# A change to a kernel

A Trainium2 kernel in raw Bass. Each change is traced through the code before it is run; then its result is given, and at the end why.

## The inputs

From the reference program:

~~~python
kernel_name = 'mk_cond_resid_d1_seqx_r4_b29770'
_drawn_inputs = setup_inputs
def setup_inputs(seed: int=0):
    np.random.seed(seed)
    _w = jnp.asarray
    def _rec_inputs():
        import jax
        import jax.numpy as jnp
        _rk = jax.random.key(seed)
        x = -0.000125 + 0.9999 * jax.random.normal(jax.random.fold_in(_rk, 1), (8, 256, 256), jnp.float32)
        _lenS = 256 - jax.random.randint(jax.random.fold_in(_rk, 7), (8,), 0, max(1, 256 // 4) + 1, jnp.int32)
        _lenS2 = 256 - jax.random.randint(jax.random.fold_in(_rk, 8), (8,), 0, max(1, 256 // 4) + 1, jnp.int32)
        cond_1024 = -0.00493535 + 1.00056 * jax.random.normal(jax.random.fold_in(_rk, 11), (8, 256), jnp.float32)
        return (x, cond_1024)
    x, cond_1024 = _rec_inputs()
    def _L0_cond_setup():
        import jax, jax.numpy as jnp
        import numpy as np
        def _lstm(x, h0, Wx, Wh, b):
            H = h0.shape[1]
            xW = jnp.einsum('ntd,dk->ntk', x, Wx) + b
            c0 = jnp.zeros_like(h0)
            def step(carry, xw_t):
                prev_h, prev_c = carry
                a = xw_t + prev_h @ Wh
                i = jax.nn.sigmoid(a[:, :H])
                f = jax.nn.sigmoid(a[:, H:2 * H])
                o = jax.nn.sigmoid(a[:, 2 * H:3 * H])
                g = jnp.tanh(a[:, 3 * H:])
                next_c = f * prev_c + i * g
                next_h = o * jnp.tanh(next_c)
                return ((next_h, next_c), next_h)
            _, hs = jax.lax.scan(step, (h0, c0), jnp.swapaxes(xW, 0, 1))
            return jnp.swapaxes(hs, 0, 1)
        key = jax.random.key(seed)
        k_x, k_h0, k_wx, k_wh = jax.random.split(key, 4)
        N, T, D, H = (64, 128, 256, 256)
        x = jax.random.normal(k_x, (N, T, D), dtype=jnp.float32)
        h0 = jax.random.normal(k_h0, (N, H), dtype=jnp.float32)
        Wx = jax.random.normal(k_wx, (D, 4 * H), dtype=jnp.float32) / jnp.sqrt(jnp.float32(D))
        Wh = jax.random.normal(k_wh, (H, 4 * H), dtype=jnp.float32) / jnp.sqrt(jnp.float32(H))
        b = jnp.zeros((4 * H,), dtype=jnp.float32)
        return {'x': x, 'h0': h0, 'Wx': Wx, 'Wh': Wh, 'b': b}
    _L0_cond_all = _L0_cond_setup()
    _L0_cond_in = {k: v for k, v in _L0_cond_all.items() if k in ('Wx', 'Wh', 'b')}
    del _L0_cond_all
    return {'x': x, 'cond_1024': cond_1024, 'L0_cond_Wx': _L0_cond_in['Wx'], 'L0_cond_Wh': _L0_cond_in['Wh'], 'L0_cond_b': _L0_cond_in['b']}
def setup_inputs(seed=0):
    import zlib
    import numpy as np
    out = dict(_drawn_inputs(seed))
    spreads = {'L0_cond_b': (0.0, 0.1)}
    factors = {'cond_1024': 4.727}
    for name, (base, spread) in spreads.items():
        noise = np.random.default_rng([zlib.crc32(name.encode()), seed]).standard_normal(out[name].shape)
        drawn = base * np.exp(spread * noise) if base else spread * noise
        out[name] = jnp.asarray(drawn.astype(out[name].dtype))
    for name, factor in factors.items():
        out[name] = (out[name] * factor).astype(out[name].dtype)
    return out
~~~

## The kernel

This version passes the check below.

~~~python
from contextlib import ExitStack
import concourse.bass as bass
from concourse import mybir
F32 = mybir.dt.float32
ALU = mybir.AluOpType
ACT = mybir.ActivationFunctionType
def lstm_residual_kernel(nc, x, cond, Wx, Wh, b, out):
    N, T, D = x.shape
    HID = cond.shape[1]
    P = 128
    U = 32
    NJ = P // U
    NC = HID // P
    NM = 4 * NC
    I, F, O, G = range(4)
    BLOCK = P // N
    NBLK = T // BLOCK
    BODY = 4
    NBODY = T // BODY
    QUAD = BODY * N
    PER = BLOCK // BODY
    W = QUAD
    LEAD = 2
    FIRST = BLOCK + LEAD
    BANKS = 6
    STEP = 2 * BANKS * N
    assert D == HID and NC == 2 and T % BLOCK == 0
    PLACE = {(F, 0): 0, (I, 0): 2, (G, 0): 3, (F, 1): 4, (I, 1): 6, (G, 1): 7, (O, 0): 8, (O, 1): 10}
    GAIN = {I: 1.0, F: 1.0, O: 1.0, G: 2.0}
    H_AT = NC * P
    H0_AT = NC * FIRST * N
    B_AT = H0_AT + NC * N
    x_steps = x.rearrange("n t d -> t n d")
    out_steps = out.rearrange("n t d -> t n d")
    with ExitStack() as ctx:
        def sb(name, shape, dt=F32):
            return ctx.enter_context(nc.sbuf_tensor(name, shape, dt))
        def pb(name):
            return ctx.enter_context(nc.psum_tensor(name, [P, 512], F32))
        def sem(name):
            return ctx.enter_context(nc.semaphore(name))
        wx = sb("wx", [P, NC, 4 * HID])
        wh = sb("wh", [P, NC, 4 * HID])
        wx_piece = [sb(f"wx_piece{s}", [P, P]) for s in range(BODY)]
        b_in = sb("b_in", [NM, P])
        bias = sb("bias", [P, NM])
        ident = sb("ident", [P, P])
        cond_in = sb("cond_in", [N, HID])
        x_first = sb("x_first", [P, D])
        x_lead = sb("x_lead", [LEAD * N, D])
        x_rows = sb("x_rows", [P, D])
        xT_first = sb("xT_first", [P, NC, FIRST * N])
        x_quad = sb("x_quad", [QUAD, D])
        xT = sb("xT", [P, NC, P])
        xT_next = sb("xT_next", [P, NC, P])
        signal = sb("signal", [1, T])
        xproj_lead = sb("xproj_lead", [P, LEAD, STEP])
        xproj = [sb(f"xproj{i}", [P, BLOCK, STEP]) for i in range(2)]
        y = sb("y", [QUAD, NBODY, D])
        h = sb("h", [P, NC, BODY, N])
        f_gate = sb("f_gate", [P, NC, N])
        o_gate = sb("o_gate", [P, NC, N])
        scan = sb("scan", [P, NC, 2, 3 * N])
        states = sb("states", [P, NC, 3 * N])
        tanh_c = sb("tanh_c", [P, NC, N])
        gates_ps = ctx.enter_context(nc.psum_tensor("gates_ps", [P, BANKS, 512], F32))
        proj_ps = pb("proj_ps")
        turn_ps = pb("turn_ps")
        def preact(t, bank, count):
            at = N * ((t - 1) % BODY)
            return gates_ps[:, bank, 0:2 * W].rearrange("p (g w) -> p g w", w=W)[:, 0:count, at:at + N]
        def scan_by(c):
            return scan[:, c, 0, :].rearrange("p (n e) -> p e n", e=3)
        def scan_add(c):
            return scan[:, c, 1, :].rearrange("p (n e) -> p e n", e=3)
        def i_and_g(c):
            flat = scan[:, c, :, :].rearrange("p k e -> p (k e)")
            return flat[:, 2:2 + 2 * (3 * N - 2)].rearrange("p (g e) -> p g e", g=2)[:, :, 0:3 * N - 2:3]
        def c_of(c):
            return states[:, c, :].rearrange("p (n e) -> p e n", e=3)[:, 2, :]
        def projected(t):
            if t < LEAD:
                return xproj_lead[:, t, :]
            return xproj[(t - LEAD) // BLOCK % 2][:, (t - LEAD) % BLOCK, :]
        wx_loaded = [sem(f"wx_loaded{c}") for c in range(NC)]
        wh_loaded = sem("wh_loaded")
        b_loaded = sem("b_loaded")
        cond_loaded = sem("cond_loaded")
        x_first_loaded = sem("x_first_loaded")
        x_rows_loaded = sem("x_rows_loaded")
        x_quad_loaded = sem("x_quad_loaded")
        y_loaded = [sem(f"y_loaded{i}") for i in range(4)]
        piece_loaded = [sem(f"piece_loaded{s}") for s in range(BODY)]
        y_stored = sem("y_stored")
        ident_set = sem("ident_set")
        zeros_set = sem("zeros_set")
        bias_set = sem("bias_set")
        wh_scaled = sem("wh_scaled")
        x_turned = sem("x_turned")
        xT_first_set = sem("xT_first_set")
        x_copied = sem("x_copied")
        piece_go = sem("piece_go")
        piece_done = sem("piece_done")
        xproj_ready = sem("xproj_ready")
        seeded = sem("seeded")
        f_done = [sem(f"f_done{c}") for c in range(NC)]
        ig_done = [sem(f"ig_done{c}") for c in range(NC)]
        o_done = [sem(f"o_done{c}") for c in range(NC)]
        f_ready = [sem(f"f_ready{c}") for c in range(NC)]
        scan_ready = [sem(f"scan_ready{c}") for c in range(NC)]
        c_ready = [sem(f"c_ready{c}") for c in range(NC)]
        factors_ready = [sem(f"factors_ready{c}") for c in range(NC)]
        h_ready = [sem(f"h_ready{c}") for c in range(NC)]
        h_turned = sem("h_turned")
        y_ready = sem("y_ready")
        block = ctx.enter_context(nc.Block())
        @block.sync
        def _(sp):
            def load_quad(g):
                t0 = FIRST + BLOCK + BODY * g
                t0, t1 = (t0, min(t0 + BODY, T)) if t0 < T else (T - BODY, T)
                sp.dma_start(x_quad[0:(t1 - t0) * N, :], x_steps[t0:t1]).then_inc(x_quad_loaded, 16)
            def load_y(w):
                sp.dma_start(y[:, w, :], x_steps[BODY * w:BODY * (w + 1)]).then_inc(y_loaded[w % 4], 16)
            def store_y(w):
                sp.wait_ge(y_ready, w + 1)
                sp.dma_start(out_steps[BODY * w:BODY * (w + 1)], y[:, w, :]).then_inc(y_stored, 16)
            def load_piece(i):
                m, c = divmod(i % (NM * NC), NC)
                sp.dma_start(wx_piece[i % BODY][:, :], Wx[P * c:P * (c + 1), P * m:P * (m + 1)]
                             ).then_inc(piece_loaded[i % BODY], 16)
            sp.dma_start(x_first[:, :], x_steps[0:BLOCK]).then_inc(x_first_loaded, 16)
            sp.dma_start(x_lead[:, :], x_steps[BLOCK:FIRST]).then_inc(x_first_loaded, 16)
            sp.dma_start(cond_in[:, :], cond[:, :]).then_inc(cond_loaded, 16)
            sp.dma_start(b_in[:, :], b.rearrange("(m p) -> m p", p=P)).then_inc(b_loaded, 16)
            sp.dma_start(wh[:, 1, :], Wh[P:2 * P, :]).then_inc(wh_loaded, 16)
            sp.dma_start(x_rows[:, :], x_steps[FIRST:FIRST + BLOCK]).then_inc(x_rows_loaded, 16)
            for i in range(BODY):
                load_piece(i)
            load_quad(0)
            load_y(0)
            load_y(1)
            for w in range(NBODY):
                for s in range(BODY):
                    t = BODY * w + s
                    if t + BODY < T:
                        sp.wait_ge(piece_done, NM + t + 1)
                        load_piece(t + BODY)
                    if s == 0 and w + 2 < NBODY:
                        load_y(w + 2)
                    if s == 2 and w > 0:
                        store_y(w - 1)
                    if s == 2 and w + 1 < NBODY:
                        sp.wait_ge(x_turned, w + 3)
                        load_quad(w + 1)
            store_y(NBODY - 1)
            sp.wait_ge(y_stored, 16 * NBODY)
        @block.gpsimd
        def _(pool):
            nc.gpsimd.memset(ident[:, :], 0.0).then_inc(ident_set, 1)
            pool.wait_ge(ident_set, 1)
            nc.gpsimd.affine_select(out=ident[:, :], in_=ident[:, :], compare_op=ALU.not_equal, fill=1.0,
                                    base=0, pattern=[[-1, P]], channel_multiplier=1).then_inc(ident_set, 1)
            for w in range(NBODY):
                for s in range(BODY):
                    t = BODY * w + s
                    if s == 2:
                        pool.wait_ge(x_quad_loaded, 16 * (w + 1))
                        if w > 0:
                            pool.wait_ge(y_ready, w)
                    if t % NC == 0:
                        pool.wait_ge(xproj_ready, BLOCK + t)
                    pool.wait_ge(piece_loaded[s], 16 * (w + 1))
                    if t % BLOCK == 0:
                        pool.wait_ge(x_copied, t + 1)
                    if t % BLOCK == 0 and t > 0:
                        pool.wait_ge(piece_done, NM + t)
                        nc.gpsimd.tensor_copy(xT[:, :, :], xT_next[:, :, :]).then_inc(piece_go, 1)
                    else:
                        nc.gpsimd.memset(signal[:, t:t + 1], 0.0).then_inc(piece_go, 1)
        @block.scalar
        def _(act):
            for c in range(NC):
                act.dma_start(wx[:, c, :], Wx[P * c:P * (c + 1), :]).then_inc(wx_loaded[c], 16)
            act.dma_start(wh[:, 0, :], Wh[0:P, :]).then_inc(wh_loaded, 16)
            def seed(t, banks):
                if t < LEAD:
                    act.wait_ge(xproj_ready, BLOCK)
                elif (t - LEAD) % BLOCK == 0:
                    act.wait_ge(xproj_ready, BLOCK * ((t - LEAD) // BLOCK + 1))
                at = N * ((t - 1) % BODY)
                places = projected(t).rearrange("p (r g n) -> p r g n", g=2, n=N)
                return nc.scalar.copy(gates_ps[:, banks, 0:2 * W].rearrange("p r (g w) -> p r g w", w=W)[:, :, :, at:at + N],
                                      places[:, banks, :, :])
            def copy_quad(w):
                act.wait_ge(x_turned, w + 3)
                nc.scalar.copy(xT_next[:, :, QUAD * (w % PER):QUAD * (w % PER + 1)],
                               turn_ps[:, 0:NC * QUAD].rearrange("p (c r) -> p c r", c=NC)).then_inc(x_copied, BODY)
            early, late = slice(0, 3), slice(3, BANKS)
            def forget(t, c):
                act.wait_ge(f_done[c], t + 1)
                nc.scalar.activation(f_gate[:, c:c + 1, :], preact(t, 2 * c, 1), ACT.Sigmoid).then_inc(f_ready[c], 1)
            def enter(t, c):
                act.wait_ge(ig_done[c], t + 1)
                nc.scalar.activation(i_and_g(c), preact(t, 2 * c + 1, 2), ACT.Sigmoid).then_inc(scan_ready[c], 1)
            def output(t, c):
                act.wait_ge(o_done[c], t + 1)
                return nc.scalar.activation(o_gate[:, c:c + 1, :], preact(t, 4 + c, 1), ACT.Sigmoid)
            def cell(t, c):
                act.wait_ge(c_ready[c], t + 1)
                return nc.scalar.activation(tanh_c[:, c, :], c_of(c), ACT.Tanh)
            seed(0, early)
            seed(0, late).then_inc(seeded, 1)
            for t in range(T):
                if t % BODY == BODY - 1:
                    copy_quad(t // BODY)
                forget(t, 0)
                enter(t, 0)
                forget(t, 1)
                if t + 1 < T:
                    seed(t + 1, early)
                enter(t, 1)
                cell(t, 0)
                output(t, 0).then_inc(factors_ready[0], 1)
                output(t, 1)
                cell(t, 1).then_inc(factors_ready[1], 1)
                if t + 1 < T:
                    seed(t + 1, late).then_inc(seeded, 1)
        @block.vector
        def _(dve):
            def copy_proj(count, m, to, steps, ps, start):
                q, c = divmod(m, NC)
                at = N * PLACE[q, c]
                dve.wait_ge(piece_done, count)
                return nc.vector.tensor_scalar(to[:, 0:steps, at:at + N],
                                               ps[:, start * N:(start + steps) * N].rearrange("p (t n) -> p t n", n=N),
                                               GAIN[q], bias[:, m:m + 1], ALU.mult, ALU.add)
            def add_x(w):
                dve.wait_ge(y_loaded[w % 4], 16 * (w // 4 + 1))
                dve.wait_ge(h_turned, w + 2)
                nc.vector.tensor_tensor(y[:, w, :], turn_ps[0:QUAD, H_AT:H_AT + D], y[:, w, :], ALU.add).then_inc(y_ready, 1)
            def step(t):
                def keep(c):
                    dve.wait_ge(f_ready[c], t + 1)
                    nc.vector.tensor_tensor(scan_add(c)[:, 2, :], f_gate[:, c, :], c_of(c), ALU.mult).then_inc(scan_ready[c], 1)
                def new_c(c):
                    dve.wait_ge(scan_ready[c], 2 * (t + 1))
                    nc.vector.tensor_tensor_scan(states[:, c, :], scan[:, c, 0, :], scan[:, c, 1, :], 0.0, ALU.mult, ALU.add
                                                 ).then_inc(c_ready[c], 1)
                def hidden(c):
                    dve.wait_ge(factors_ready[c], t + 1)
                    nc.vector.tensor_tensor(h[:, c, t % BODY, :], o_gate[:, c, :], tanh_c[:, c, :], ALU.mult
                                            ).then_inc(h_ready[c], 1)
                keep(0)
                new_c(0)
                keep(1)
                new_c(1)
                hidden(0)
                hidden(1)
            nc.vector.memset(states[:, :, :], 0.0).then_inc(zeros_set, 1)
            for c in range(NC):
                nc.vector.memset(scan_by(c)[:, 0, :], 0.0).then_inc(zeros_set, 1)
                nc.vector.memset(scan_by(c)[:, 1, :], 2.0).then_inc(zeros_set, 1)
                nc.vector.memset(scan_add(c)[:, 1, :], -1.0).then_inc(zeros_set, 1)
            nc.vector.memset(h[:, :, 0:BODY - 1, :], 0.0).then_inc(zeros_set, 1)
            for tile in (xproj_lead, *xproj):
                nc.vector.memset(tile[:, :, :], 0.0).then_inc(zeros_set, 1)
            dve.wait_ge(x_turned, 1)
            nc.vector.tensor_copy(xT_first[:, :, :].rearrange("p c r -> p (c r)"), turn_ps[:, 0:H0_AT]
                                  ).then_inc(xT_first_set, 1)
            nc.vector.tensor_scalar(bias[:, 0:NC * G], turn_ps[:, B_AT:B_AT + NC * G], GAIN[I], None, ALU.mult
                                    ).then_inc(bias_set, 1)
            nc.vector.tensor_scalar(bias[:, NC * G:NM], turn_ps[:, B_AT + NC * G:B_AT + NM], GAIN[G], None, ALU.mult
                                    ).then_inc(bias_set, 1)
            for c in range(NC):
                nc.vector.tensor_scalar(h[:, c, BODY - 1, :], turn_ps[:, H0_AT + N * c:H0_AT + N * (c + 1)], 1.0, None,
                                        ALU.mult).then_inc(h_ready[c], 1)
            dve.wait_ge(bias_set, 2)
            dve.wait_ge(zeros_set, 11)
            first_ps = [proj_ps, *(gates_ps[:, i, :] for i in range(BANKS)), turn_ps]
            for m in range(NM):
                copy_proj(m + 1, m, xproj_lead, LEAD, first_ps[m], 0)
                copy_proj(m + 1, m, xproj[0], BLOCK, first_ps[m], LEAD).then_inc(xproj_ready, NC)
            dve.wait_ge(wh_loaded, 16 * NC)
            nc.vector.tensor_scalar(wh[:, :, G * HID:4 * HID], wh[:, :, G * HID:4 * HID], 2.0, None, ALU.mult
                                    ).then_inc(wh_scaled, 1)
            dve.wait_ge(x_turned, 2)
            nc.vector.tensor_copy(xT[:, :, :].rearrange("p c r -> p (c r)"), turn_ps[:, 0:NC * P]).then_inc(x_copied, 1)
            for k in range(NBLK):
                for s in range(BLOCK):
                    step(BLOCK * k + s)
                    if s % NC == NC - 1:
                        m = s // NC
                        copy_proj(NM + BLOCK * k + s + 1, m, xproj[(k + 1) % 2], BLOCK, proj_ps, 0).then_inc(xproj_ready, NC)
                    if s % BODY == 0 and (k or s):
                        add_x(PER * k + s // BODY - 1)
            add_x(NBODY - 1)
        @block.tensor
        def _(pe):
            def turn_x():
                for c in range(NC):
                    last = nc.tensor.transpose(turn_ps[:, P * c:P * (c + 1)], x_rows[:, P * c:P * (c + 1)], ident[:, :])
                last.then_inc(x_turned, 1)
            def turn_quad():
                for c in range(NC):
                    last = nc.tensor.transpose(turn_ps[:, QUAD * c:QUAD * (c + 1)], x_quad[:, P * c:P * (c + 1)],
                                               ident[0:QUAD, 0:QUAD])
                last.then_inc(x_turned, 1)
            def turn_h(c):
                return nc.tensor.transpose(turn_ps[0:QUAD, H_AT + P * c:H_AT + P * (c + 1)],
                                           h[:, c, :, :].rearrange("p t n -> p (t n)"), ident[:, :])
            def recur(c, q, to, z0=0, z1=BODY, cols=U):
                bank, at = PLACE[q, to] // 2, W * (PLACE[q, to] % 2) + N * z0
                for j in range(P // cols):
                    col = HID * q + P * to + cols * j
                    last = nc.tensor.matmul(gates_ps[cols * j:cols * (j + 1), bank, at:at + N * (z1 - z0)],
                                            wh[:, c, col:col + cols], h[:, c, z0:z1, :].rearrange("p t n -> p (t n)"),
                                            start=False, stop=(c == NC - 1), skip_group_check=True)
                return last
            def step(t, s):
                z = (s - 1) % BODY
                one = (z, z + 1)
                pe.wait_ge(h_ready[0], t + (s + 1))
                for q in (F, I, G):
                    recur(0, q, 0)
                recur(0, F, 1)
                pe.wait_ge(h_ready[1], t + (s + 1))
                recur(1, F, 0, *one).then_inc(f_done[0], 1)
                recur(1, I, 0, *one)
                recur(1, G, 0, *one).then_inc(ig_done[0], 1)
                recur(1, F, 1).then_inc(f_done[1], 1)
                pe.wait_ge(seeded, t + (s + 1))
                for q in (I, G):
                    recur(0, q, 1)
                recur(1, I, 1, *one)
                recur(1, G, 1, *one).then_inc(ig_done[1], 1)
                if s == 0:
                    turn_h(0)
                for c in range(NC):
                    last = recur(c, O, 0)
                last.then_inc(o_done[0], 1)
                if s == 0:
                    turn_h(1).then_inc(h_turned, 1)
                recur(0, O, 1, *((1, BODY) if s == 0 else (0, s)))
                recur(1, O, 1).then_inc(o_done[1], 1)
                c = s % NC
                pe.wait_ge(piece_go, t + (s + 1))
                last = nc.tensor.matmul(proj_ps[:, 0:P], wx_piece[s][:, :], xT[:, c, :], start=(c == 0), stop=(c == NC - 1),
                                        skip_group_check=True)
                last.then_inc(piece_done, 1)
                if s == 2:
                    turn_quad()
            def warm_up(count):
                for _ in range(count):
                    nc.tensor.matmul(gates_ps[:, BANKS - 1, 0:P], ident[:, :], ident[:, :], start=True, stop=True)
            pe.wait_ge(ident_set, 2)
            warm_up(12)
            pe.wait_ge(x_first_loaded, 32)
            for c in range(NC):
                at = FIRST * N * c
                nc.tensor.transpose(turn_ps[:, at:at + P], x_first[:, P * c:P * (c + 1)], ident[:, :])
                nc.tensor.transpose(turn_ps[:, at + P:at + FIRST * N], x_lead[:, P * c:P * (c + 1)],
                                    ident[0:LEAD * N, 0:LEAD * N])
            pe.wait_ge(cond_loaded, 16)
            for c in range(NC):
                nc.tensor.transpose(turn_ps[:, H0_AT + N * c:H0_AT + N * (c + 1)], cond_in[:, P * c:P * (c + 1)],
                                    ident[0:N, 0:N])
            pe.wait_ge(b_loaded, 16)
            nc.tensor.transpose(turn_ps[:, B_AT:B_AT + NM], b_in[:, :], ident[0:NM, 0:NM]).then_inc(x_turned, 1)
            warm_up(4)
            pe.wait_ge(xT_first_set, 1)
            pe.wait_ge(bias_set, 2)
            for c in range(NC):
                pe.wait_ge(h_ready[c], 1)
            first_ps = [proj_ps, *(gates_ps[:, i, :] for i in range(BANKS)), turn_ps]
            for c in range(NC):
                pe.wait_ge(wx_loaded[c], 16)
                for m in range(NM):
                    last = nc.tensor.matmul(first_ps[m][:, 0:FIRST * N], wx[:, c, P * m:P * (m + 1)], xT_first[:, c, :],
                                            start=(c == 0), stop=(c == NC - 1), skip_group_check=True)
                    if c == NC - 1:
                        last.then_inc(piece_done, 1)
            pe.wait_ge(xproj_ready, BLOCK)
            pe.wait_ge(x_rows_loaded, 16)
            turn_x()
            pe.wait_ge(wh_scaled, 1)
            pe.wait_ge(seeded, 1)
            pe.wait_ge(x_copied, 1)
            with pe.Fori(0, T, BODY) as t:
                for s in range(BODY):
                    step(t, s)
            for c in range(NC):
                pe.wait_ge(h_ready[c], T + 1)
            pe.wait_ge(x_copied, T + 1)
            turn_h(0)
            turn_h(1).then_inc(h_turned, 1)
_INS = ['x', 'cond_1024', 'L0_cond_Wx', 'L0_cond_Wh', 'L0_cond_b']
_OUTS = [((8, 256, 256), 'float32')]
def kernel(**inputs):
    import numpy as _np
    import concourse.bacc as _bacc
    from concourse import mybir as _mybir
    from concourse.bass_utils import run_bass_kernel_spmd as _run
    nc = _bacc.Bacc("TRN2", target_bir_lowering=False, num_devices=1)
    arrays, args = {}, []
    for name in _INS:
        a = _np.ascontiguousarray(inputs[name])
        arrays[f"in_{name}_dram"] = a
        args.append(nc.dram_tensor(f"in_{name}_dram", a.shape, _mybir.dt.from_np(a.dtype), kind="ExternalInput").ap())
    for i, (shape, dtype) in enumerate(_OUTS):
        dt = _mybir.dt.from_np(_np.dtype(dtype))
        args.append(nc.dram_tensor(f"out_{i}_dram", shape, dt, kind="ExternalOutput").ap())
    lstm_residual_kernel(nc, *args)
    r = _run(nc, [arrays], core_ids=[0])
    got = tuple(r.results[0][f"out_{i}_dram"] for i in range(len(_OUTS)))
    return got[0]
~~~

## The check

Each version is built for the chip and then run in the instruction-level simulator with its race detector on. The run must end, and the outputs must be finite and agree with the reference within bounds. A version can fail by a data race, a semaphore race, a deadlock, NaN or inf, wrong values, a read of memory that it has not written, or a refusal by the build. The simulator fills memory that was never written with NaN and refuses most reads of bytes that still belong to an earlier tile. The race detector takes semaphore waits and drains, with what follows from them, as order. Queue order serves between TensorE's matmuls and transposes, except in the row-tile case below; on another engine it does not order a compute instruction's write after an earlier compute instruction's read, whatever the distance. It also counts as data races, when nothing orders them, two engines on one PSUM bank and 32-partition quadrant, reads included; two matmuls from different row tiles of one tiling mode into one bank and quadrant; and two Pool instructions in which different Q7 cores both read or both write the same 16 partitions, the cores being counted from each operand's start partition. A wait on an engine's compute instruction covers its earlier compute instructions. Most reads of SBUF or PSUM bytes last written under another tensor's name are refused, padding included.

## Change 1, to the kernel above

~~~diff
--- before.py
+++ after.py
@@ -54,7 +54,7 @@
         xT = sb("xT", [P, NC, P])
         xT_next = sb("xT_next", [P, NC, P])
         signal = sb("signal", [1, T])
-        xproj_lead = sb("xproj_lead", [P, LEAD, STEP])
+        xproj_first = sb("xproj_first", [P, FIRST, STEP])
         xproj = [sb(f"xproj{i}", [P, BLOCK, STEP]) for i in range(2)]
         y = sb("y", [QUAD, NBODY, D])
         h = sb("h", [P, NC, BODY, N])
@@ -79,9 +79,12 @@
         def c_of(c):
             return states[:, c, :].rearrange("p (n e) -> p e n", e=3)[:, 2, :]
         def projected(t):
-            if t < LEAD:
-                return xproj_lead[:, t, :]
+            if t < FIRST:
+                return xproj_first[:, t, :]
             return xproj[(t - LEAD) // BLOCK % 2][:, (t - LEAD) % BLOCK, :]
+        first_ps = [proj_ps, *(gates_ps[:, i, :] for i in range(BANKS)), turn_ps]
+        FIRST_ORDER = (NM - 1, *range(NM - 1))
+        BY_DVE, BY_ACT = FIRST_ORDER[0:NC * 2], FIRST_ORDER[NC * 2:NM]
         wx_loaded = [sem(f"wx_loaded{c}") for c in range(NC)]
         wh_loaded = sem("wh_loaded")
         b_loaded = sem("b_loaded")
@@ -131,10 +134,9 @@
                              ).then_inc(piece_loaded[i % BODY], 16)
             sp.dma_start(x_first[:, :], x_steps[0:BLOCK]).then_inc(x_first_loaded, 16)
             sp.dma_start(x_lead[:, :], x_steps[BLOCK:FIRST]).then_inc(x_first_loaded, 16)
-            sp.dma_start(cond_in[:, :], cond[:, :]).then_inc(cond_loaded, 16)
-            sp.dma_start(b_in[:, :], b.rearrange("(m p) -> m p", p=P)).then_inc(b_loaded, 16)
-            sp.dma_start(wh[:, 1, :], Wh[P:2 * P, :]).then_inc(wh_loaded, 16)
+            sp.dma_start(wx[:, 0, :], Wx[0:P, :]).then_inc(wx_loaded[0], 16)
             sp.dma_start(x_rows[:, :], x_steps[FIRST:FIRST + BLOCK]).then_inc(x_rows_loaded, 16)
+            sp.dma_start(wh[:, 0, :], Wh[0:P, :]).then_inc(wh_loaded, 16)
             for i in range(BODY):
                 load_piece(i)
             load_quad(0)
@@ -161,6 +163,8 @@
             pool.wait_ge(ident_set, 1)
             nc.gpsimd.affine_select(out=ident[:, :], in_=ident[:, :], compare_op=ALU.not_equal, fill=1.0,
                                     base=0, pattern=[[-1, P]], channel_multiplier=1).then_inc(ident_set, 1)
+            for tile in (xproj_first, *xproj):
+                nc.gpsimd.memset(tile[:, :, :], 0.0).then_inc(zeros_set, 1)
             for w in range(NBODY):
                 for s in range(BODY):
                     t = BODY * w + s
@@ -180,13 +184,14 @@
                         nc.gpsimd.memset(signal[:, t:t + 1], 0.0).then_inc(piece_go, 1)
         @block.scalar
         def _(act):
-            for c in range(NC):
-                act.dma_start(wx[:, c, :], Wx[P * c:P * (c + 1), :]).then_inc(wx_loaded[c], 16)
-            act.dma_start(wh[:, 0, :], Wh[0:P, :]).then_inc(wh_loaded, 16)
+            act.dma_start(b_in[:, :], b.rearrange("(m p) -> m p", p=P)).then_inc(b_loaded, 16)
+            act.dma_start(cond_in[:, :], cond[:, :]).then_inc(cond_loaded, 16)
+            act.dma_start(wx[:, 1, :], Wx[P:2 * P, :]).then_inc(wx_loaded[1], 16)
+            act.dma_start(wh[:, 1, :], Wh[P:2 * P, :]).then_inc(wh_loaded, 16)
             def seed(t, banks):
-                if t < LEAD:
+                if t == 0:
                     act.wait_ge(xproj_ready, BLOCK)
-                elif (t - LEAD) % BLOCK == 0:
+                elif t >= FIRST and (t - LEAD) % BLOCK == 0:
                     act.wait_ge(xproj_ready, BLOCK * ((t - LEAD) // BLOCK + 1))
                 at = N * ((t - 1) % BODY)
                 places = projected(t).rearrange("p (r g n) -> p r g n", g=2, n=N)
@@ -209,6 +214,17 @@
             def cell(t, c):
                 act.wait_ge(c_ready[c], t + 1)
                 return nc.scalar.activation(tanh_c[:, c, :], c_of(c), ACT.Tanh)
+            act.wait_ge(zeros_set, 1)
+            nc.scalar.activation(o_gate[:, :, :], states[:, :, 0:N], ACT.Sigmoid)
+            act.wait_ge(bias_set, 2)
+            act.wait_ge(zeros_set, 11)
+            for m in BY_ACT:
+                q, c = divmod(m, NC)
+                at = N * PLACE[q, c]
+                act.wait_ge(piece_done, FIRST_ORDER.index(m) + 1)
+                nc.scalar.activation(xproj_first[:, :, at:at + N],
+                                     first_ps[m][:, 0:FIRST * N].rearrange("p (t n) -> p t n", n=N), ACT.Identity,
+                                     bias=bias[:, m:m + 1], scale=GAIN[q]).then_inc(xproj_ready, NC)
             seed(0, early)
             seed(0, late).then_inc(seeded, 1)
             for t in range(T):
@@ -263,8 +279,6 @@
                 nc.vector.memset(scan_by(c)[:, 1, :], 2.0).then_inc(zeros_set, 1)
                 nc.vector.memset(scan_add(c)[:, 1, :], -1.0).then_inc(zeros_set, 1)
             nc.vector.memset(h[:, :, 0:BODY - 1, :], 0.0).then_inc(zeros_set, 1)
-            for tile in (xproj_lead, *xproj):
-                nc.vector.memset(tile[:, :, :], 0.0).then_inc(zeros_set, 1)
             dve.wait_ge(x_turned, 1)
             nc.vector.tensor_copy(xT_first[:, :, :].rearrange("p c r -> p (c r)"), turn_ps[:, 0:H0_AT]
                                   ).then_inc(xT_first_set, 1)
@@ -275,17 +289,16 @@
             for c in range(NC):
                 nc.vector.tensor_scalar(h[:, c, BODY - 1, :], turn_ps[:, H0_AT + N * c:H0_AT + N * (c + 1)], 1.0, None,
                                         ALU.mult).then_inc(h_ready[c], 1)
+            dve.wait_ge(x_turned, 2)
+            nc.vector.tensor_copy(xT[:, :, :].rearrange("p c r -> p (c r)"), turn_ps[:, H_AT:H_AT + NC * P]
+                                  ).then_inc(x_copied, 1)
             dve.wait_ge(bias_set, 2)
             dve.wait_ge(zeros_set, 11)
-            first_ps = [proj_ps, *(gates_ps[:, i, :] for i in range(BANKS)), turn_ps]
-            for m in range(NM):
-                copy_proj(m + 1, m, xproj_lead, LEAD, first_ps[m], 0)
-                copy_proj(m + 1, m, xproj[0], BLOCK, first_ps[m], LEAD).then_inc(xproj_ready, NC)
+            for m in BY_DVE:
+                copy_proj(FIRST_ORDER.index(m) + 1, m, xproj_first, FIRST, first_ps[m], 0).then_inc(xproj_ready, NC)
             dve.wait_ge(wh_loaded, 16 * NC)
             nc.vector.tensor_scalar(wh[:, :, G * HID:4 * HID], wh[:, :, G * HID:4 * HID], 2.0, None, ALU.mult
                                     ).then_inc(wh_scaled, 1)
-            dve.wait_ge(x_turned, 2)
-            nc.vector.tensor_copy(xT[:, :, :].rearrange("p c r -> p (c r)"), turn_ps[:, 0:NC * P]).then_inc(x_copied, 1)
             for k in range(NBLK):
                 for s in range(BLOCK):
                     step(BLOCK * k + s)
@@ -299,7 +312,7 @@
         def _(pe):
             def turn_x():
                 for c in range(NC):
-                    last = nc.tensor.transpose(turn_ps[:, P * c:P * (c + 1)], x_rows[:, P * c:P * (c + 1)], ident[:, :])
+                    last = nc.tensor.transpose(turn_ps[:, H_AT + P * c:H_AT + P * (c + 1)], x_rows[:, P * c:P * (c + 1)], ident[:, :])
                 last.then_inc(x_turned, 1)
             def turn_quad():
                 for c in range(NC):
@@ -354,7 +367,7 @@
                 for _ in range(count):
                     nc.tensor.matmul(gates_ps[:, BANKS - 1, 0:P], ident[:, :], ident[:, :], start=True, stop=True)
             pe.wait_ge(ident_set, 2)
-            warm_up(12)
+            warm_up(6)
             pe.wait_ge(x_first_loaded, 32)
             for c in range(NC):
                 at = FIRST * N * c
@@ -367,22 +380,22 @@
                                     ident[0:N, 0:N])
             pe.wait_ge(b_loaded, 16)
             nc.tensor.transpose(turn_ps[:, B_AT:B_AT + NM], b_in[:, :], ident[0:NM, 0:NM]).then_inc(x_turned, 1)
-            warm_up(4)
+            warm_up(3)
             pe.wait_ge(xT_first_set, 1)
             pe.wait_ge(bias_set, 2)
             for c in range(NC):
                 pe.wait_ge(h_ready[c], 1)
-            first_ps = [proj_ps, *(gates_ps[:, i, :] for i in range(BANKS)), turn_ps]
             for c in range(NC):
                 pe.wait_ge(wx_loaded[c], 16)
-                for m in range(NM):
+                for m in FIRST_ORDER:
                     last = nc.tensor.matmul(first_ps[m][:, 0:FIRST * N], wx[:, c, P * m:P * (m + 1)], xT_first[:, c, :],
                                             start=(c == 0), stop=(c == NC - 1), skip_group_check=True)
                     if c == NC - 1:
                         last.then_inc(piece_done, 1)
+                    if c == NC - 1 and m == NM - 1:
+                        pe.wait_ge(x_rows_loaded, 16)
+                        turn_x()
             pe.wait_ge(xproj_ready, BLOCK)
-            pe.wait_ge(x_rows_loaded, 16)
-            turn_x()
             pe.wait_ge(wh_scaled, 1)
             pe.wait_ge(seeded, 1)
             pe.wait_ge(x_copied, 1)
~~~

### Trace

Step 1. The hunks in order.
- `xproj_lead` [P,2,96] becomes `xproj_first` [P,18,96]; `xproj` is unchanged.
- `projected(t)` takes `xproj_first` for t < 18. `first_ps` moves up, and `FIRST_ORDER`, `BY_DVE` and `BY_ACT` are new.
- SP's loads: wx half 0, x_rows, wh half 0. `cond_in` and `b_in` leave SP.
- Pool: three memsets (`xproj_first`, `xproj[0]`, `xproj[1]`), each adding 1 to `zeros_set`.
- ACT's loads: b_in, cond_in, wx half 1, wh half 1. The waits in `seed` are reworded.
- ACT gains `wait_ge(zeros_set, 1)`, a Sigmoid of `states` into `o_gate`, waits for bias_set 2 and zeros_set 11, and four Identity evacuations.
- DVE loses its three xproj memsets. Its xT copy moves earlier and reads `turn_ps` from H_AT. It evacuates only four groups.
- PE: `turn_x` writes at H_AT, warm-ups shrink, the order is `FIRST_ORDER`, and turn_x sits inside the loop.

Step 2. Numbers: N=8, P=128, NC=2, NM=8, BLOCK=16, FIRST=18, STEP=96, H_AT=256, H0_AT=288, B_AT=304. FIRST_ORDER = (7,0,1,2,3,4,5,6), BY_DVE = (7,0,1,2), BY_ACT = (3,4,5,6).

Step 3. Do the loads still pay their semaphores? wx_loaded[0] gets 16 from SP and wx_loaded[1] gets 16 from ACT. wh_loaded gets 16 + 16, and DVE waits for 32. cond_loaded and b_loaded get 16 each. Every wait asks for the full count, so none can pass on part of a transfer.

Step 4. Is the first projected group handed over correctly? In the c=1 pass piece_done rises to 1 for m=7, to 2 for m=0, and to 8 for m=6. The readers wait for `FIRST_ORDER.index(m) + 1`: m=7 waits 1, m=2 waits 4, m=3 waits 5, m=6 waits 8. The counts match. Later waits start at NM+1 = 9, as before.

Step 5. Do the readers collide on banks? m=0 is proj_ps, m=1..6 are gates banks 0..5, m=7 is turn_ps. DVE reads turn_ps, proj_ps and gates banks 0 and 1; ACT reads gates banks 2 to 5. PE has finished each group's matmuls before its piece_done increment. `seed(0, early)` writes banks 0 to 2 only after xproj_ready reaches 16, which needs all eight increments of 2. PE's recurrence waits for `seeded`. No overlap.

Step 6. Can turn_x disturb turn_ps? It writes columns 256:512, across h0 (288:304) and bias (304:312). DVE's reads of those precede bias_set 2 and h_ready, and PE waits for both before the first matmul. Group m=7 occupies columns 0:144 and has had c=0 and c=1 before turn_x, so the cleared bits harm nothing. DVE waits for x_turned 2 before touching turn_ps again, then copies xT and m=7. The next PE write there is turn_h in step 0, after `wh_scaled`, which follows both DVE reads. The bank is clean.

Step 7. Do gates_ps bits still suit `start=False`? The Trainium skill's page on PSUM says that bits live in the bank and that engine writes leave them alone. The c=0 matmuls with start=True and their c=1 partners leave columns 0:144 set in banks 0 to 5, and turn_x is in another bank. Seeds in columns 0:64 are therefore accumulated onto.

Step 8. Does the schedule of seeds hold? t=0 waits for 16; t=1..17 read xproj_first, all written by then. t=18 waits for 16·2 = 32 and reads xproj[1][0], filled by DVE at k=0. t=34 waits for 48 and reads xproj[0], filled at k=1. The last, t=255, reads xproj[253//16 % 2] = xproj[1], slot 13. DVE's k=0 writes to xproj[1] follow Pool's memset through zeros_set 11. The unused places 1, 5, 9 and 11 are zeroed by Pool in all three tiles.

Step 9. Are the new ACT operands legal? Identity takes a [P,18,8] PSUM input, an fp32 SBUF output and a [P,1] bias; ScalarE may read PSUM. `states[:, :, 0:N]` and `o_gate` are both [P,2,8]. Growth in SBUF is 6 KiB in a total near 115 KiB, far from the limit.

Step 10. Who raises `zeros_set` now? DVE raises it for states (1), for six scan memsets (to 7) and for h (to 8). Pool raises it three times. The total is 11, so both waits for 11 need every increment and are sound.

Step 11. And the wait for 1? ACT runs:
`act.wait_ge(zeros_set, 1)`
`nc.scalar.activation(o_gate[:, :, :], states[:, :, 0:N], ACT.Sigmoid)`
The intended setter is DVE's `nc.vector.memset(states[:, :, :], 0.0).then_inc(zeros_set, 1)`. Pool's `nc.gpsimd.memset(tile[:, :, :], 0.0).then_inc(zeros_set, 1)` on xproj_first also brings the count from 0 to 1. Is there an order between them? Pool waits only for its own ident_set 1 before the affine_select, and for nothing of DVE. DVE's memset of states waits for nothing at all. Nothing orders the two, so either increment can meet the wait.

Step 12. What follows? If Pool's increment came first, ACT would read states before or during DVE's memset. In simulated time DVE's small memset, its first instruction, should finish well before Pool's ident memset, affine_select and 1728-element memset. The value read is then zero and the run itself continues, but the wait remains one that different increments can meet. The result in o_gate is overwritten later by `output`, so values are not affected. Before the change zeros_set had one incrementing engine, in queue order.

Step 13. Does xproj_ready share the defect, being raised by DVE and ACT? Its smallest wait is 16, the whole of 8·2, and DVE's next increment needs piece_done 10 from PE, which lies past PE's own wait for 16. Those waits need every increment. wh_loaded is alike: the full sum only.

Step 14. Could anything hang? PE's turn_x waits on an SP load only. DVE needs x_turned 2, then piece_done 1 to 4; ACT needs bias_set, zeros_set 11 and piece_done up to 8. None waits on PE's later wait for 16. No cycle.

Step 15. Weighing. Values, banks, counts and progress all hold. The fault is the wait for zeros_set 1, which DVE and Pool can each satisfy unordered. Its form is a semaphore race. The unordered read of states is the data race behind it, and ranks second because the DVE increment is the likely one in simulated time. The forecast is a semaphore race.

Verdict before the run: it fails with a semaphore race (chance of passing: 6 in 100).

### Result

The version failed with a semaphore race.

~~~text
SemaphoreRace: Activation (I-1700) waits for semaphore $118 zeros_set >= 1, which can be met by DVE (I-6481) (incremented it to 1) and also by Pool (I-892) (incremented it to 9), Pool (I-893) (incremented it to 10), Pool (I-894) (incremented it to 11): on hardware the wait may pass after either.
~~~

## Trying a fix

Step 11 found it: the message's Activation I-1700 is the wait for `zeros_set` >= 1, DVE's I-6481 is the `states` memset, and Pool's I-892 to I-894 (9 to 11) are its xproj memsets. The repair gives Pool's three increments their own semaphore.

~~~diff
--- before.py
+++ after.py
@@ -98,4 +98,5 @@
         ident_set = sem("ident_set")
         zeros_set = sem("zeros_set")
+        xproj_zeroed = sem("xproj_zeroed")
         bias_set = sem("bias_set")
         wh_scaled = sem("wh_scaled")
@@ -165,5 +166,5 @@
                                     base=0, pattern=[[-1, P]], channel_multiplier=1).then_inc(ident_set, 1)
             for tile in (xproj_first, *xproj):
-                nc.gpsimd.memset(tile[:, :, :], 0.0).then_inc(zeros_set, 1)
+                nc.gpsimd.memset(tile[:, :, :], 0.0).then_inc(xproj_zeroed, 1)
             for w in range(NBODY):
                 for s in range(BODY):
@@ -218,5 +219,6 @@
             nc.scalar.activation(o_gate[:, :, :], states[:, :, 0:N], ACT.Sigmoid)
             act.wait_ge(bias_set, 2)
-            act.wait_ge(zeros_set, 11)
+            act.wait_ge(zeros_set, 8)
+            act.wait_ge(xproj_zeroed, 3)
             for m in BY_ACT:
                 q, c = divmod(m, NC)
@@ -294,5 +296,6 @@
                                   ).then_inc(x_copied, 1)
             dve.wait_ge(bias_set, 2)
-            dve.wait_ge(zeros_set, 11)
+            dve.wait_ge(zeros_set, 8)
+            dve.wait_ge(xproj_zeroed, 3)
             for m in BY_DVE:
                 copy_proj(FIRST_ORDER.index(m) + 1, m, xproj_first, FIRST, first_ps[m], 0).then_inc(xproj_ready, NC)
~~~

Only DVE raises `zeros_set` now, in queue order: 1 for `states`, 6 for `scan`, 1 for `h`, so the wait for 1 has one setter and the waits for 8 need all. Pool's 3 are awaited in full before ACT or DVE fills `xproj_first`. A count too high would deadlock, but 8 and 3 add up. What remains is a fault hidden behind the first; the shared `xproj_ready` and the moved `turn_x` look ordered. Chance of passing: 89 in 100.

The patched version passed the check.

The pass confirms the separate counts: 8 from DVE on `zeros_set` and 3 from Pool on `xproj_zeroed`; the patched version was not run on a chip. The patch cures the fault and gives up no part of the change. ACT's wait for 8 is more than its own reads and writes ask for, but the replaced wait for 11 already asked for it. Moving the `states` increment to its own semaphore, with the waits for 11 lowered to 10, should also serve; that was not run.

## Why change 1 failed

The check's rule decides: a wait that two engines can each satisfy, with no order between their increments, is a semaphore race. The waits for 11 needed all of 8 + 3 and were sound.

On a chip the early wait could let the Sigmoid read `states` before its memset (not run). By the code its result in `o_gate` is overwritten by `output` before `hidden` reads it, so the output would not be harmed; only the checker objects here.

The passing kernel had all 11 increments on DVE and waited only for 11.

The trace in hindsight. The forecast was right. Step 11 decided it, with step 10's count behind it, and step 12's guess that DVE's increment lands first in simulated time is borne out. The patched version's pass, with the same order, banks and `turn_x` placement, settles the doubts closed in steps 3 to 9, 13 and 14 for the simulator only. The second fault named in step 15, the unordered read of `states`, was not reported; the patched version does not have it, since only DVE raises `zeros_set` there.

To carry over. When work that signals a shared semaphore moves to another engine, recheck every wait on it below the full sum: such a wait is a semaphore race where different sets of the two engines' increments can meet it, unless something else orders them.
